# A change to a kernel

A Trainium2 kernel in Tile. Each change is traced through the code before it is run; then its result is given, and at the end why.

## The inputs

The reference program's inputs, by name, type and shape:

~~~text
L0_attn_x: float32 [1, 2048, 512]
L0_attn_ln1_g: float32 [512]
L0_attn_ln1_b: float32 [512]
L0_attn_ln2_g: float32 [512]
L0_attn_ln2_b: float32 [512]
L0_attn_tm_decay: float32 [512]
L0_attn_tm_first: float32 [512]
L0_attn_tm_mk: float32 [1, 1, 512]
L0_attn_tm_mv: float32 [1, 1, 512]
L0_attn_tm_mr: float32 [1, 1, 512]
L0_attn_Wk: float32 [512, 512]
L0_attn_Wv: float32 [512, 512]
L0_attn_Wr: float32 [512, 512]
L0_attn_Wo: float32 [512, 512]
L0_attn_cm_mk: float32 [1, 1, 512]
L0_attn_cm_mr: float32 [1, 1, 512]
L0_attn_Wkey: float32 [2048, 512]
L0_attn_Wval: float32 [512, 2048]
L0_attn_Wcr: float32 [512, 512]
L0_ffn_w_gate_up: float32 [4096, 512]
L0_ffn_w_down: float32 [512, 2048]
~~~

## The kernel

This version passes the check below.

~~~python
from collections import deque
from contextlib import ExitStack
import concourse.bass as bass
import concourse.tile as tile
from concourse import mybir
from concourse._compat import with_exitstack
from concourse.masks import make_identity
F32 = mybir.dt.float32
AF = mybir.ActivationFunctionType
ALU = mybir.AluOpType
I32 = mybir.dt.int32
SYNC = mybir.DependencyInfo(mybir.DependencyClass.Sync, mybir.DependencyReason.SCHED_ONLY)
P = 128
H = 512
NC = H // P
TB = 512
NT = TB // P
HB = TB // 2
EPS = 1e-5
PLAIN = 2
WAIT = 5
STEP = 1.72
SHARE = 0.88
WARM = 44
PP0 = -1e38
LN1G, LN1B, LN2G, LN2B, FIRST, MK, MV, MR, CK, CR = range(10)
NVEC = 10
WK, WV, WR, WO, WCR = range(5)
WKEY = 5
WVAL = 9
WG = 13
WU = 17
WDN = 21
NW = 25
A11, A12, A22, A21, S1, S2, S3, S4 = range(8)
B11, B12, B21, B22, T1, T2, T4 = range(7)
T3 = B12
@with_exitstack
def rwkv_ffn_kernel(
    ctx: ExitStack,
    tc: tile.TileContext,
    x: bass.AP,
    vecs: bass.AP,
    w: bass.AP,
    out: bass.AP,
):
    nc = tc.nc
    ntok = x.shape[0]
    NB = ntok // TB
    x_t = x.rearrange("(b t p) h -> b p t h", t=NT, p=P)
    out_t = out.rearrange("(b t p) h -> b p t h", t=NT, p=P)
    const = ctx.enter_context(tc.tile_pool(name="const", bufs=1))
    wring = ctx.enter_context(tc.tile_pool(name="wring", bufs=12))
    tokp = ctx.enter_context(tc.tile_pool(name="tokp", bufs=5))
    htp = ctx.enter_context(tc.tile_pool(name="htp", bufs=2))
    opp = ctx.enter_context(tc.tile_pool(name="opp", bufs=3))
    qp = ctx.enter_context(tc.tile_pool(name="qp", bufs=36))
    prep = ctx.enter_context(tc.tile_pool(name="prep", bufs=6))
    small = ctx.enter_context(tc.tile_pool(name="small", bufs=3))
    ps = ctx.enter_context(tc.tile_pool(name="ps", bufs=8, space=bass.MemoryType.PSUM))
    dram = ctx.enter_context(tc.tile_pool(name="dram", bufs=1, space=bass.MemoryType.DRAM))
    def q_tile(name):
        return qp.tile([P, 2, HB], F32, tag="q", name=name)
    def tok_tile(name):
        return tokp.tile([P, NT, H], F32, tag="tok", name=name)
    def bank():
        return ps.tile([P, 2, HB], F32, tag="ps", name="ps")
    sums = [
        dram.tile([4, P, 2, HB], F32, tag=f"sum{n}", name=f"sum{n}") for n in range(NW)
    ]
    latest = []
    def paced(load):
        if latest:
            tc.add_manual_dep(load.ins, latest[0], SYNC, reason="pace")
    def raw_quarters(n, eng):
        raw = []
        for k in range(4):
            t = wring.tile([P, 2, HB], F32, tag="w", name="w")
            eng.dma_start(t, w[n, k])
            raw.append(t)
        return raw
    def prepare(n, pool):
        raw = []
        for k in range(4):
            tag = "q" if pool is qp else "raw"
            t = pool.tile([P, 2, HB], F32, tag=tag, name=tag)
            paced(nc.gpsimd.dma_start(t, w[n, k]))
            raw.append(t)
        yield 1
        a11, a12, a22, a21 = raw
        for k, o, i0, i1, op in (
            (0, a22, a21, a22, ALU.add),
            (2, a21, a11, a21, ALU.subtract),
            (1, a11, a22, a11, ALU.subtract),
            (3, a12, a12, a11, ALU.subtract),
        ):
            tt(o, i0, i1, op)
            nc.gpsimd.dma_start(sums[n][k], o)
            yield
    def weight(n, q):
        if q >= 4:
            need_sums(n)
        t = wring.tile([P, 2, HB], F32, tag="w", name="w")
        nc.sync.dma_start(t, w[n, q] if q < 4 else sums[n][q - 4])
        return t
    def load_x(b, queues=None):
        t = tok_tile("x")
        for k in range(NT):
            eng = queues[k] if queues else nc.sync
            paced(eng.dma_start(t[:, k, :], x_t[b][:, k, :]))
        return t
    spent = [0.0]
    slack = [0.0]
    put_off = deque()
    background = deque()
    def cost(n, fixed=0.135, per=0.00107):
        spent[0] += max(0.17, fixed + per * n)
    def later(fn, ticks=1):
        put_off.append([ticks - 1, fn])
    def flush():
        while put_off:
            put_off.popleft()[1]()
    def run_one(wait):
        ready, gen, name = background[0]
        if ready is not None and not ready():
            assert not wait, name
            return False
        try:
            r = next(gen)
        except StopIteration:
            background.popleft()
            finished.add(name)
            return True
        return wait or r is None
    finished = set()
    preps = deque()
    credit = [0.0, 0.0]
    def prep_one():
        item = preps[0]
        if item[1] > 0:
            return False
        try:
            if next(item[2]) is not None:
                item[1] = WAIT
        except StopIteration:
            preps.popleft()
            finished.add(("sums", item[0]))
            if len(preps) > 1 and item[3] > 1:
                begin(preps[1])
            elif preps:
                begin(preps[0])
        return True
    def begin(item):
        if not item[4]:
            item[4] = True
            next(item[2])
            item[1] = WAIT
    def prepare_all(ns, pool, depth):
        empty = not preps
        for n in ns:
            preps.append([n, 0, prepare(n, pool), depth, False])
        if empty:
            for item in list(preps)[:depth]:
                begin(item)
    def need_sums(n):
        while ("sums", n) not in finished:
            begin(preps[0])
            preps[0][1] = 0
            prep_one()
    def due():
        for item in put_off:
            item[0] -= 1
        while put_off and put_off[0][0] < 0:
            put_off.popleft()[1]()
    def tick(length=STEP):
        for item in preps:
            item[1] -= 1
        slack[0] = max(min(slack[0] + SHARE * length - spent[0], 2.5), -2.5)
        spent[0] = 0.0
        credit[0] = min(credit[0] + credit[1], 2.0)
        while slack[0] > 0 and (background or preps):
            go = False
            if preps and credit[0] >= 1 and prep_one():
                credit[0] -= 1
                go = True
            elif background:
                go = run_one(False)
            slack[0] -= spent[0]
            spent[0] = 0.0
            if not go:
                break
    def push(name, gen, ready=None):
        background.append((ready, gen, name))
    def urgent(name, gen):
        background.appendleft((None, gen, name))
    def need(name):
        while name not in finished:
            run_one(True)
        slack[0] = min(slack[0], 0.0)
        spent[0] = 0.0
    vec = const.tile([P, NVEC, NC], F32, name="vec")
    nc.scalar.dma_start(vec, vecs)
    xin = {0: load_x(0, (nc.sync, nc.scalar, nc.sync, nc.scalar))}
    first = {WK: raw_quarters(WK, nc.sync)}
    first[WR] = raw_quarters(WR, nc.scalar)
    first[WV] = raw_quarters(WV, nc.sync)
    ident = const.tile([P, P], F32, name="ident")
    make_identity(nc, ident)
    warm = const.tile([P, 1], F32, name="warm")
    nc.vector.memset(warm, 0.0)
    nc.scalar.activation(warm, warm, AF.Exp)
    pt = ps.tile([P, 2, HB], F32, tag="ps", name="warm")
    for _ in range(WARM):
        nc.tensor.transpose(pt[:, 0, 0:P], ident, ident)
    onem = const.tile([P, 5, NC], F32, name="onem")
    nfirst = const.tile([P, NC], F32, name="nfirst")
    def constants():
        nc.vector.tensor_scalar(onem, vec[:, MK : CR + 1, :], -1.0, 1.0, ALU.mult, ALU.add)
        nc.vector.tensor_scalar(nfirst, vec[:, FIRST, :], -1.0, PP0, ALU.mult, ALU.add)
    carry = {}
    for s in "ab":
        carry[s] = const.tile([P, NC, 1], F32, name=f"carry_{s}")
        nc.vector.memset(carry[s], 0.0)
    def vcol(row, c):
        return vec[:, row, c : c + 1]
    def size(ap):
        n = 1
        for d in ap.shape[1:]:
            n *= d
        return n
    def tt(out, a, b, op):
        nc.vector.tensor_tensor(out, a, b, op)
        cost(size(out))
    def ts(out, *args):
        nc.vector.tensor_scalar(out, *args)
        cost(size(out), 0.1, 0.00085)
    def stt(out, *args):
        nc.vector.scalar_tensor_tensor(out, *args)
        cost(size(out))
    def moments(src, mv):
        for t in range(NT):
            st = small.tile([P, 6], F32, tag="st", name="st")
            nc.vector.bn_stats(st, src[:, t, :])
            nc.vector.bn_aggr(mv[:, t, :], st)
            cost(512)
            cost(0)
            yield
    def rsqrt(v, y, n):
        a = small.tile([P, n], F32, tag=f"a{n}", name="a")
        yi = y.bitcast(I32)
        ts(yi, v.bitcast(I32), 1, None, ALU.logical_shift_right)
        ts(yi, yi, -1.0, float(0x5F3759DF), ALU.mult, ALU.add)
        yield
        for _ in range(3):
            stt(a, y, -0.5, y, ALU.mult, ALU.mult)
            tt(a, a, v, ALU.mult)
            stt(y, a, 1.5, y, ALU.add, ALU.mult)
            yield
    def scaled(src, dst, mv, rstd):
        for t in range(NT):
            ts(
                dst[:, t, :],
                src[:, t, :],
                mv[:, t, 0:1],
                rstd[:, t : t + 1],
                ALU.subtract,
                ALU.mult,
            )
            yield
    def transposed(h, evacuate):
        for c in range(NC):
            pt = bank()
            flat = pt.rearrange("p a b -> p (a b)")
            for t in range(NT):
                nc.tensor.transpose(
                    flat[:, t * P : (t + 1) * P], h[:, t, c * P : (c + 1) * P], ident
                )
            evacuate(c, flat)
            spent[0] += 0.4
            yield
    def shifted_norm(s, h, hT, g, b, then=None):
        nc.vector.tensor_copy(hT[:, :, 0:1], carry[s])
        cost(0)
        def evacuate(c, pt):
            nc.scalar.activation(
                hT[:, c, 1:], pt, AF.Identity, bias=vcol(b, c), scale=vcol(g, c)
            )
            if then is not None:
                then(c)
        yield from transposed(h, evacuate)
        yield 1
        nc.vector.tensor_copy(carry[s], hT[:, :, TB : TB + 1])
        cost(0)
    def sums_of(B):
        for o, i0, i1 in (T1, B12, B11), (T2, B22, T1), (T4, B21, T2), (T3, B22, B12):
            tt(B[o], B[i0], B[i1], ALU.subtract)
            yield
    live_ops = [0]
    def op_free():
        return live_ops[0] < 3
    def op_tile(name):
        assert op_free(), name
        live_ops[0] += 1
        m = opp.tile([P, 7, 2, HB], F32, tag="op", name=name)
        return m, [m[:, k] for k in range(7)]
    def op_done():
        live_ops[0] -= 1
    def mix(key, hT, row, plain=False, at_once=False):
        m, B = op_tile("mix")
        ops[key] = B
        def dst(c):
            k = c // 2
            return m[:, 2 * k : 2 * k + 2, c % 2, :]
        def shifted(c):
            nc.scalar.activation(
                dst(c),
                hT[:, c, 0:TB].rearrange("p (j t) -> p j t", j=2),
                AF.Copy,
                scale=onem[:, row - MK, c : c + 1],
            )
        def mixed(c):
            stt(
                dst(c),
                hT[:, c, 1:].rearrange("p (j t) -> p j t", j=2),
                vcol(row, c),
                dst(c),
                ALU.mult,
                ALU.add,
            )
        if at_once:
            return lambda c: (shifted(c), mixed(c))
        return mix_steps(B, shifted, mixed, plain)
    def mix_steps(B, shifted, mixed, plain):
        shifted(0)
        shifted(1)
        yield 1
        for c in range(NC):
            mixed(c)
            if c + 2 < NC:
                shifted(c + 2)
            yield
        if not plain:
            yield from sums_of(B)
    held = []
    def release():
        while held:
            held.pop(0)()
            tick()
    def pop_held():
        if held:
            held.pop(0)()
            tick()
    def unit(weights, Bs, sink, by_token, done=None, free=None, final=False):
        acc, tmp = {}, {}
        last = len(weights) - 1
        def product(z, a, b, first, between=None):
            if first:
                acc[z] = bank()
            pz = acc[z]
            wt = [weight(n, a) for n in weights]
            for g, wg in enumerate(wt):
                act = Bs[g][b]
                for m in range(2):
                    for k in range(2):
                        lo = slice(m * P, (m + 1) * P)
                        lhsT = act[:, k, lo] if by_token else wg[:, k, lo]
                        rhs = wg[:, k, :] if by_token else act[:, k, :]
                        mm = nc.tensor.matmul(
                            pz[:, m, :],
                            lhsT=lhsT,
                            rhs=rhs,
                            start=first and g == 0 and m == 0 and k == 0,
                            stop=g == last and k == 1,
                            skip_group_check=True,
                        )
                latest[:] = [mm.ins.name]
                due()
                if g < last:
                    tick()
                    if between is not None and g > 0:
                        between()
        def snapshot(name):
            tmp[name] = q_tile(name)
            nc.scalar.copy(tmp[name], acc["z"])
        def add(z, name):
            tt(tmp[name], acc[z], tmp[name], ALU.add)
        def step1():
            product("z", A11, B11, True, pop_held)
            snapshot("s1")
        def step2():
            product("v", A12, B21, True)
            add("v", "s1")
            sink(0, 0, tmp["s1"])
        def step3():
            product("z", S2, T2, False)
            snapshot("u2")
        def step4():
            product("x", S4, B22, True)
        def step5():
            product("z", S1, T1, False)
            snapshot("u4")
            def rest():
                add("x", "u4b")
                sink(0, 1, tmp["u4b"])
            def both():
                tt(tmp["u2"], tmp["u2"], tmp["u4"], ALU.subtract)
                tmp["u4b"] = tmp["u4"]
                rest()
            later(both, 1)
        def step6():
            product("z", S3, T3, False)
            sink(1, 1, acc["z"])
        def step7():
            if final:
                sink(1, 0, tmp["u2"])
                product("z", A22, T4, False)
                sink(1, 0, acc["z"], True)
                return
            product("z", A22, T4, False)
            add("z", "u2")
            sink(1, 0, tmp["u2"])
            if free is not None:
                free()
            if done is not None:
                later(done, 2)
        order = (step1, step2, None, step3, step4, None, step5)
        if last > 0:
            order = (step1, step4, step3, step2, step5)
        for s in order:
            if s is None:
                pop_held()
            else:
                s()
                tick()
        held.extend((step6, step7))
    def plain_unit(n, B, sink, by_token, done=None, free=None, chunks_first=False):
        wq = first.pop(n, None) or raw_quarters(n, nc.sync)
        acc = {}
        quads = [(i, j) for i in range(2) for j in range(2)]
        if chunks_first:
            order = [(kc, [q]) for kc in range(NC) for q in quads]
        else:
            order = [(kc, [q]) for q in quads for kc in range(NC)]
        for kc, qs in order:
            kb, k = divmod(kc, 2)
            for i, j in qs:
                if kc == 0:
                    acc[i, j] = bank()
                act = B[(B11, B12, B21, B22)[2 * kb + j]]
                wg = wq[(A11, A12, A21, A22)[2 * i + kb]]
                for m in range(2):
                    lo = slice(m * P, (m + 1) * P)
                    mm = nc.tensor.matmul(
                        acc[i, j][:, m, :],
                        lhsT=act[:, k, lo] if by_token else wg[:, k, lo],
                        rhs=wg[:, k, :] if by_token else act[:, k, :],
                        start=kc == 0 and m == 0,
                        stop=kc == NC - 1,
                        skip_group_check=True,
                    )
                latest[:] = [mm.ins.name]
                if kc % 2 == 1:
                    due()
                if kc == NC - 1:
                    sink(i, j, acc[i, j])
                if kc % 2 == 1:
                    tick()
        if free is not None:
            free()
        if done is not None:
            later(done, 2)
    def product_of(b, n, name, sink, by_token, done=None, free=op_done):
        if (b, name) not in ops:
            flush()
        need((b, name))
        B = ops.pop((b, name))
        if b < PLAIN and n <= WO:
            plain_unit(n, B, sink, by_token, done, free, b == 0 and name == "k")
        else:
            unit([n], [B], sink, by_token, done, free)
    x1s, ops, hTs = {}, {}, {}
    def residual(b, xb, mv, rstd):
        shift = small.tile([P, NT], F32, tag="shift", name="shift")
        tt(shift, mv[:, :, 0], rstd, ALU.mult)
        ts(shift, shift, -1.0, None, ALU.mult)
        x1 = tok_tile("x1")
        x1s[b] = x1
        for t in range(NT):
            nc.scalar.activation(
                x1[:, t, :],
                xb[:, t, :],
                AF.Identity,
                bias=shift[:, t : t + 1],
                scale=rstd[:, t : t + 1],
            )
            spent[0] += 0.4
            yield
    def time_norm(b):
        xb = xin.pop(b)
        mv = small.tile([P, NT, 2], F32, tag="mv", name="mv")
        yield from moments(xb, mv)
        var = small.tile([P, 2 * NT], F32, tag="var2", name="var2")
        ts(var[:, :NT], mv[:, :, 1], EPS, None, ALU.add)
        ts(var[:, NT:], mv[:, :, 1], 1.0 + EPS, EPS * EPS, ALU.mult, ALU.add)
        two = small.tile([P, 2 * NT], F32, tag="two", name="two")
        yield from rsqrt(var, two, 2 * NT)
        rstd, both = two[:, :NT], two[:, NT:]
        h = tok_tile("h")
        yield from scaled(xb, h, mv, both)
        hT = htp.tile([P, NC, TB + 1], F32, tag="hT", name="hT_a")
        hTs[b, "a"] = hT
        tails[b] = residual(b, xb, mv, rstd)
        if b == 0:
            constants()
            then = mix((0, "k"), hT, MK, True, True)
            finished.add((0, "k"))
            yield from shifted_norm("a", h, hT, LN1G, LN1B, then)
        else:
            yield 1
            yield from shifted_norm("a", h, hT, LN1G, LN1B)
    tails = {}
    def push_residual(b):
        def run():
            yield from tails.pop(b)
        push(("x1", b), run())
    def time_mix(b, name):
        row = {"k": MK, "r": MR, "v": MV}[name]
        yield from mix((b, name), hTs[b, "a"], row, b < PLAIN)
    def push_mix(b, name, gen):
        push((b, name), gen, op_free)
    qs = {}
    def k_unit(b):
        q = qs[b] = {}
        def sink(i, j, c):
            r = q_tile("r")
            for o in range(2):
                n = 2 * i + o
                nc.scalar.activation(
                    r[:, o, :], c[:, o, :], AF.Relu, bias=nfirst[:, n : n + 1], scale=-1.0
                )
            e = q_tile("e")
            q[i, j] = e
            nc.scalar.activation(e, r, AF.Exp, scale=-1.0)
            nc.scalar.activation(r, r, AF.Exp)
            later(lambda: stt(e, e, 0.5, r, ALU.mult, ALU.mult), 2)
        product_of(b, WK, "k", sink, False)
    def r_unit(b):
        q = qs[b]
        def sink(i, j, c):
            sg = q_tile("sg")
            nc.scalar.activation(sg, c, AF.Tanh, scale=0.5)
            later(lambda: stt(q[i, j], sg, 1.0, q[i, j], ALU.add, ALU.mult), 1)
        product_of(b, WR, "r", sink, False)
    def hidden_sums(key, q, plain=False):
        B = {B11: q[0, 0], B12: q[0, 1], B21: q[1, 0], B22: q[1, 1]}
        ops[key] = B
        if plain:
            finished.add(key)
        else:
            for t in (T1, T2, T4):
                B[t] = q_tile("t")
            urgent(key, sums_of(B))
    def v_unit(b):
        q = qs[b]
        def sink(i, j, c):
            tt(q[i, j], c, q[i, j], ALU.mult)
        def done():
            hidden_sums((b, "g"), q, b < PLAIN)
        product_of(b, WV, "v", sink, False, done)
    def block_view(t, i, j):
        return t[:, 2 * j : 2 * j + 2, i * HB : (i + 1) * HB]
    def out_unit(b):
        need(("x1", b))
        def sink(i, j, c):
            v = block_view(x1s[b], i, j)
            tt(v, c, v, ALU.add)
        product_of(b, WO, "g", sink, True, free=None)
    gates = {}
    def channel_norm(b):
        x1 = x1s[b]
        mv = small.tile([P, NT, 2], F32, tag="mv", name="mv")
        yield from moments(x1, mv)
        var = small.tile([P, NT], F32, tag="var", name="var")
        ts(var, mv[:, :, 1], EPS, None, ALU.add)
        rstd = small.tile([P, NT], F32, tag="rstd", name="rstd")
        yield from rsqrt(var, rstd, NT)
        h = tok_tile("h")
        yield from scaled(x1, h, mv, rstd)
        hT = htp.tile([P, NC, TB + 1], F32, tag="hT", name="hT_b")
        hTs[b, "b"] = hT
        yield 1
        yield from shifted_norm("b", h, hT, LN2G, LN2B)
    def channel_mix(b, name):
        yield from mix((b, name), hTs[b, "b"], {"cr": CR, "ck": CK}[name])
    def gate_unit(b):
        def sink(i, j, c):
            s = q_tile("sr")
            nc.scalar.activation(s, c, AF.Tanh, scale=0.5)
            gates[b, i, j] = s
        product_of(b, WCR, "cr", sink, True)
    def up_unit(b, g):
        s = {}
        def sink(i, j, c):
            t = q_tile("s")
            nc.scalar.activation(t, c, AF.Silu)
            s[i, j] = t
        unit(
            [WKEY + g],
            [ops[b, "ck"]],
            sink,
            False,
            lambda: hidden_sums((b, g), s),
            op_done if g == 3 else None,
        )
    resid = [dram.tile([P, NT, H], F32, tag=f"res{b}", name=f"res{b}") for b in range(NB)]
    class Lazy:
        def __init__(self, key):
            self.key = key
        def __getitem__(self, b):
            while self.key not in ops:
                assert put_off, self.key
                flush()
            if b in (T1, T2, T3, T4):
                while self.key not in finished:
                    run_one(True)
            return ops[self.key][b]
    def down_unit(b):
        def sink(i, j, c):
            s = gates.pop((b, i, j))
            stt(s, s, 1.0, c, ALU.add, ALU.mult)
            v = block_view(x1s[b], i, j)
            stt(v, s, 0.5, v, ALU.mult, ALU.add)
        def done():
            nc.sync.dma_start(resid[b], x1s.pop(b))
        unit([WVAL + g for g in range(4)], [Lazy((b, g)) for g in range(4)], sink, True, done)
    rs = {}
    loads = {}
    def load_resid(b):
        r = tok_tile("resid")
        paced(nc.sync.dma_start(r, resid[b]))
        loads[b] = r, load_x(b)
    def ffn_in(b):
        r, xr = loads.pop(b)
        for t in range(NT):
            tt(r[:, t, :], r[:, t, :], xr[:, t, :], ALU.add)
            yield
        rs[b] = r
        mv = small.tile([P, NT, 2], F32, tag="mv", name="mv")
        yield from moments(r, mv)
        var = small.tile([P, NT], F32, tag="var", name="var")
        ts(var, mv[:, :, 1], EPS, None, ALU.add)
        rstd = small.tile([P, NT], F32, tag="rstd", name="rstd")
        yield from rsqrt(var, rstd, NT)
        z = tok_tile("z")
        yield from scaled(r, z, mv, rstd)
        m, B = op_tile("zT")
        ops[b, "z"] = B
        yield 1
        def evacuate(c, pt):
            k = c // 2
            nc.scalar.copy(
                m[:, 2 * k : 2 * k + 2, c % 2, :], pt.rearrange("p (j t) -> p j t", j=2)
            )
        yield from transposed(z, evacuate)
        yield 1
        yield from sums_of(B)
    gated = {}
    def ffn_gate(b, g):
        s = gated[b, g] = {}
        def sink(i, j, c):
            t = q_tile("s")
            nc.scalar.activation(t, c, AF.Silu)
            s[i, j] = t
        unit([WG + g], [ops[b, "z"]], sink, False)
    def ffn_up(b, g):
        s = gated.pop((b, g))
        def sink(i, j, c):
            tt(s[i, j], c, s[i, j], ALU.mult)
        unit(
            [WU + g],
            [ops[b, "z"]],
            sink,
            False,
            lambda: hidden_sums((b, "f", g), s),
            op_done if g == 3 else None,
        )
    def ffn_down(b):
        final = b == NB - 1
        def sink(i, j, c, last=False):
            v = block_view(rs[b], i, j)
            tt(v, c, v, ALU.add)
            if final and (i, j) == (1, 0) and not last:
                return
            eng = nc.sync if final else nc.gpsimd
            eng.dma_start(
                out_t[b][:, 2 * j : 2 * j + 2, i * HB : (i + 1) * HB],
                rs[b][:, 2 * j : 2 * j + 2, i * HB : (i + 1) * HB],
            )
        unit(
            [WDN + g for g in range(4)],
            [Lazy((b, "f", g)) for g in range(4)],
            sink,
            True,
            final=final,
        )
    early = [WCR] + [WKEY + g for g in range(4)] + [WVAL + g for g in range(4)]
    late = [n + g for g in range(4) for n in (WG, WU)] + [WDN + g for g in range(4)]
    ctx.enter_context(
        tc.manual_schedule(
            engines={mybir.EngineType.PE, mybir.EngineType.DVE, mybir.EngineType.Activation}
        )
    )
    push("norm0", time_norm(0))
    need("norm0")
    for n in "rv":
        push_mix(0, n, time_mix(0, n))
    push_residual(0)
    credit[1] = 0.5
    k_unit(0)
    prepare_all(early, qp, 2)
    xin[1] = load_x(1)
    push("norm1", time_norm(1))
    for n in "krv":
        push_mix(1, n, time_mix(1, n))
    push_residual(1)
    r_unit(0)
    v_unit(0)
    k_unit(1)
    out_unit(0)
    push("normb0", channel_norm(0))
    push_mix(0, "cr", channel_mix(0, "cr"))
    push_mix(0, "ck", channel_mix(0, "ck"))
    r_unit(1)
    v_unit(1)
    prepare_all((WK, WR, WV, WO), prep, 1)
    for b in range(NB):
        nxt = b + 2 < NB
        if nxt:
            xin[b + 2] = load_x(b + 2)
        if b == NB - 1:
            load_resid(0)
        gate_unit(b)
        if b + 1 < NB:
            out_unit(b + 1)
        need((b, "ck"))
        if nxt:
            push(f"norm{b + 2}", time_norm(b + 2))
        for g in range(4):
            up_unit(b, g)
            if b == 1 and g == 0:
                prepare_all(late, prep, 1)
                credit[1] = 0.33
            if g == 0:
                if nxt:
                    push_mix(b + 2, "k", time_mix(b + 2, "k"))
                    push_residual(b + 2)
                    push_mix(b + 2, "r", time_mix(b + 2, "r"))
                if b + 1 < NB:
                    push(f"normb{b + 1}", channel_norm(b + 1))
                if nxt:
                    push_mix(b + 2, "v", time_mix(b + 2, "v"))
                if b + 1 < NB:
                    push_mix(b + 1, "cr", channel_mix(b + 1, "cr"))
                    push_mix(b + 1, "ck", channel_mix(b + 1, "ck"))
        if b == NB - 1:
            push(("ffn", 0), ffn_in(0), op_free)
        down_unit(b)
        if nxt:
            for n, u in (("k", k_unit), ("r", r_unit), ("v", v_unit)):
                u(b + 2)
    for b in range(NB):
        for g in range(4):
            if b == 0 or g > 0:
                need(("ffn", b))
                ffn_gate(b, g)
            if g == 0 and b + 1 < NB:
                load_resid(b + 1)
            ffn_up(b, g)
            if g == 1 and b + 1 < NB:
                push(("ffn", b + 1), ffn_in(b + 1), op_free)
        if b + 1 < NB:
            need(("ffn", b + 1))
            ffn_gate(b + 1, 0)
        ffn_down(b)
    release()
    flush()
def _layout(inputs):
    import numpy as np
    def get(name):
        return np.asarray(inputs["L0_" + name])
    x = np.ascontiguousarray(get("attn_x").reshape(-1, H))
    names = ["ln1_g", "ln1_b", "ln2_g", "ln2_b", "tm_first", "tm_mk", "tm_mv", "tm_mr", "cm_mk", "cm_mr"]
    vecs = np.stack([get("attn_" + n).reshape(NC, P).T for n in names], axis=1)
    gu = get("ffn_w_gate_up")
    half = gu.shape[0] // 2
    gate, up = gu[:half], gu[half:]
    key, val, down = get("attn_Wkey"), get("attn_Wval"), get("ffn_w_down")
    blocks = [get("attn_" + n) for n in ("Wk", "Wv", "Wr", "Wo", "Wcr")]
    blocks += [key[j * H : (j + 1) * H] for j in range(4)]
    blocks += [val[:, j * H : (j + 1) * H] for j in range(4)]
    blocks += [gate[j * H : (j + 1) * H] for j in range(4)]
    blocks += [up[j * H : (j + 1) * H] for j in range(4)]
    blocks += [down[:, j * H : (j + 1) * H] for j in range(4)]
    def quarter(m, i, j):
        q = m[i * HB : (i + 1) * HB, j * HB : (j + 1) * HB]
        return q.T.reshape(2, P, HB).transpose(1, 0, 2)
    w = np.stack(
        [
            np.stack([quarter(m, i, j) for i, j in ((0, 0), (0, 1), (1, 1), (1, 0))])
            for m in blocks
        ]
    )
    return {"x": x, "vecs": np.ascontiguousarray(vecs), "w": np.ascontiguousarray(w)}
def kernel(**inputs):
    import concourse.bacc as bacc
    from concourse.bass_utils import run_bass_kernel_spmd
    shape = tuple(inputs["L0_attn_x"].shape)
    nc = bacc.Bacc("TRN2", target_bir_lowering=False, num_devices=1)
    arrays, args = {}, []
    for name, a in _layout(inputs).items():
        arrays[f"in_{name}"] = a
        args.append(
            nc.dram_tensor(f"in_{name}", a.shape, mybir.dt.from_np(a.dtype), kind="ExternalInput").ap()
        )
    o = nc.dram_tensor("out_0", arrays["in_x"].shape, F32, kind="ExternalOutput").ap()
    with tile.TileContext(nc) as tc:
        rwkv_ffn_kernel(tc, *args, o)
    r = run_bass_kernel_spmd(nc, [arrays], core_ids=[0])
    return r.results[0]["out_0"].reshape(shape)
~~~

## The check

Each version is built for the chip and then run in the instruction-level simulator with its race detector on. The run must end, and the outputs must be finite and agree with the reference within bounds. A version can fail by a data race, a semaphore race, a deadlock, NaN or inf, wrong values, a read of memory that it has not written, or a refusal by the build. The simulator fills memory that was never written with NaN and refuses most reads of bytes that still belong to an earlier tile. Tile gives a tile its slot at its first write; tiles of one tag take their slots in the order in which the code first writes them, while other ready work may be reordered; a deadlock over slots is found when the kernel is built. The race detector takes semaphore waits and drains, with what follows from them, as order. Queue order serves between TensorE's matmuls and transposes, except in the row-tile case below; on another engine it does not order a compute instruction's write after an earlier compute instruction's read, whatever the distance. It also counts as data races, when nothing orders them, two engines on one PSUM bank and 32-partition quadrant, reads included; two matmuls from different row tiles of one tiling mode into one bank and quadrant; and two Pool instructions in which different Q7 cores both read or both write the same 16 partitions, the cores being counted from each operand's start partition. A wait on an engine's compute instruction covers its earlier compute instructions. Most reads of SBUF or PSUM bytes last written under another tensor's name are refused, padding included.

## Change 1, to the kernel above

~~~diff
--- before.py
+++ after.py
@@ -120,18 +120,27 @@
     def flush():
         while put_off:
             put_off.popleft()[1]()
+    def step(item, wait):
+        try:
+            r = next(item[1])
+        except StopIteration:
+            background.remove(item)
+            finished.add(item[2])
+            return True
+        return True if wait or r is None else None
     def run_one(wait):
-        ready, gen, name = background[0]
-        if ready is not None and not ready():
-            assert not wait, name
-            return False
-        try:
-            r = next(gen)
-        except StopIteration:
-            background.popleft()
-            finished.add(name)
-            return True
-        return wait or r is None
+        blocked = False
+        for item in list(background)[:3]:
+            ready = item[0]
+            if ready is not None and not item[3]:
+                if blocked or not ready():
+                    blocked = True
+                    continue
+                item[3] = True
+            if step(item, wait):
+                return True
+        assert not wait
+        return False
     finished = set()
     preps = deque()
     credit = [0.0, 0.0]
@@ -190,9 +199,9 @@
             if not go:
                 break
     def push(name, gen, ready=None):
-        background.append((ready, gen, name))
+        background.append([ready, gen, name, False])
     def urgent(name, gen):
-        background.appendleft((None, gen, name))
+        background.appendleft([None, gen, name, False])
     def need(name):
         while name not in finished:
             run_one(True)
@@ -238,7 +247,7 @@
         nc.vector.scalar_tensor_tensor(out, *args)
         cost(size(out))
     def moments(src, mv):
-        for t in range(NT):
+        for t in range(src.shape[1]):
             st = small.tile([P, 6], F32, tag="st", name="st")
             nc.vector.bn_stats(st, src[:, t, :])
             nc.vector.bn_aggr(mv[:, t, :], st)
@@ -278,15 +287,13 @@
             evacuate(c, flat)
             spent[0] += 0.4
             yield
-    def shifted_norm(s, h, hT, g, b, then=None):
+    def shifted_norm(s, h, hT, g, b):
         nc.vector.tensor_copy(hT[:, :, 0:1], carry[s])
         cost(0)
         def evacuate(c, pt):
             nc.scalar.activation(
                 hT[:, c, 1:], pt, AF.Identity, bias=vcol(b, c), scale=vcol(g, c)
             )
-            if then is not None:
-                then(c)
         yield from transposed(h, evacuate)
         yield 1
         nc.vector.tensor_copy(carry[s], hT[:, :, TB : TB + 1])
@@ -302,11 +309,12 @@
         assert op_free(), name
         live_ops[0] += 1
         m = opp.tile([P, 7, 2, HB], F32, tag="op", name=name)
-        return m, [m[:, k] for k in range(7)]
+        return m, {k: m[:, k] for k in range(7)}
     def op_done():
         live_ops[0] -= 1
-    def mix(key, hT, row, plain=False, at_once=False):
+    def mix(key, hT, row, plain=False):
         m, B = op_tile("mix")
+        B["key"] = key
         ops[key] = B
         def dst(c):
             k = c // 2
@@ -327,10 +335,6 @@
                 ALU.mult,
                 ALU.add,
             )
-        if at_once:
-            return lambda c: (shifted(c), mixed(c))
-        return mix_steps(B, shifted, mixed, plain)
-    def mix_steps(B, shifted, mixed, plain):
         shifted(0)
         shifted(1)
         yield 1
@@ -339,6 +343,7 @@
             if c + 2 < NC:
                 shifted(c + 2)
             yield
+        finished.add(B["key"])
         if not plain:
             yield from sums_of(B)
     held = []
@@ -438,7 +443,7 @@
         acc = {}
         quads = [(i, j) for i in range(2) for j in range(2)]
         if chunks_first:
-            order = [(kc, [q]) for kc in range(NC) for q in quads]
+            order = [(kc, [(i, j)]) for j in range(2) for kc in range(NC) for i in range(2)]
         else:
             order = [(kc, [q]) for q in quads for kc in range(NC)]
         for kc, qs in order:
@@ -469,39 +474,49 @@
             free()
         if done is not None:
             later(done, 2)
+    class Lazy:
+        def __init__(self, key, plain=False):
+            self.key = key
+            self.sums = () if plain else (T1, T2, T3, T4)
+        def __getitem__(self, b):
+            while self.key not in ops:
+                assert put_off, self.key
+                flush()
+            if b in self.sums:
+                while (*self.key, "t") not in finished:
+                    run_one(True)
+            return ops[self.key][b]
     def product_of(b, n, name, sink, by_token, done=None, free=op_done):
         if (b, name) not in ops:
             flush()
-        need((b, name))
-        B = ops.pop((b, name))
-        if b < PLAIN and n <= WO:
+        plain = b < PLAIN and n <= WO
+        B = Lazy((b, name), plain)
+        if name != "g":
+            need((b, name))
+        if plain:
             plain_unit(n, B, sink, by_token, done, free, b == 0 and name == "k")
         else:
             unit([n], [B], sink, by_token, done, free)
     x1s, ops, hTs = {}, {}, {}
-    def residual(b, xb, mv, rstd):
-        shift = small.tile([P, NT], F32, tag="shift", name="shift")
-        tt(shift, mv[:, :, 0], rstd, ALU.mult)
-        ts(shift, shift, -1.0, None, ALU.mult)
+    def residual(b, xb, cols):
         x1 = tok_tile("x1")
         x1s[b] = x1
-        for t in range(NT):
-            nc.scalar.activation(
-                x1[:, t, :],
-                xb[:, t, :],
-                AF.Identity,
-                bias=shift[:, t : t + 1],
-                scale=rstd[:, t : t + 1],
-            )
+        for t, (mean, scale) in enumerate(cols):
+            shift = small.tile([P, 1], F32, tag="shift", name="shift")
+            stt(shift, mean, -1.0, scale, ALU.mult, ALU.mult)
+            nc.scalar.activation(x1[:, t, :], xb[:, t, :], AF.Identity, bias=shift, scale=scale)
             spent[0] += 0.4
             yield
+    def affine(var, mv):
+        n = mv.shape[1]
+        ts(var[:, :n], mv[:, :, 1], EPS, None, ALU.add)
+        ts(var[:, n : 2 * n], mv[:, :, 1], 1.0 + EPS, EPS * EPS, ALU.mult, ALU.add)
     def time_norm(b):
         xb = xin.pop(b)
         mv = small.tile([P, NT, 2], F32, tag="mv", name="mv")
         yield from moments(xb, mv)
         var = small.tile([P, 2 * NT], F32, tag="var2", name="var2")
-        ts(var[:, :NT], mv[:, :, 1], EPS, None, ALU.add)
-        ts(var[:, NT:], mv[:, :, 1], 1.0 + EPS, EPS * EPS, ALU.mult, ALU.add)
+        affine(var, mv)
         two = small.tile([P, 2 * NT], F32, tag="two", name="two")
         yield from rsqrt(var, two, 2 * NT)
         rstd, both = two[:, :NT], two[:, NT:]
@@ -509,25 +524,74 @@
         yield from scaled(xb, h, mv, both)
         hT = htp.tile([P, NC, TB + 1], F32, tag="hT", name="hT_a")
         hTs[b, "a"] = hT
-        tails[b] = residual(b, xb, mv, rstd)
-        if b == 0:
-            constants()
-            then = mix((0, "k"), hT, MK, True, True)
-            finished.add((0, "k"))
-            yield from shifted_norm("a", h, hT, LN1G, LN1B, then)
-        else:
-            yield 1
-            yield from shifted_norm("a", h, hT, LN1G, LN1B)
+        tails[b] = residual(b, xb, [(mv[:, t, 0:1], rstd[:, t : t + 1]) for t in range(NT)])
+        yield 1
+        yield from shifted_norm("a", h, hT, LN1G, LN1B)
+    def first_norm():
+        xb = xin.pop(0)
+        hT = htp.tile([P, NC, TB + 1], F32, tag="hT", name="hT_a")
+        hTs[0, "a"] = hT
+        h = tok_tile("h")
+        m, B = op_tile("mix")
+        ops[0, "k"] = B
+        finished.add((0, "k"))
+        nc.vector.tensor_copy(hT[:, :, 0:1], carry["a"])
+        cols = []
+        for j in range(2):
+            mv = small.tile([P, 2, 2], F32, tag="mv", name="mv")
+            for _ in moments(xb[:, 2 * j : 2 * j + 2, :], mv):
+                pass
+            var = small.tile([P, 4], F32, tag="var2", name="var2")
+            affine(var, mv)
+            two = small.tile([P, 4], F32, tag="two", name="two")
+            for _ in rsqrt(var, two, 4):
+                pass
+            for t in range(2):
+                cols.append((mv[:, t, 0:1], two[:, t : t + 1]))
+                ts(
+                    h[:, 2 * j + t, :],
+                    xb[:, 2 * j + t, :],
+                    mv[:, t, 0:1],
+                    two[:, 2 + t : 3 + t],
+                    ALU.subtract,
+                    ALU.mult,
+                )
+            if j == 0:
+                constants()
+            at = slice(j * HB, (j + 1) * HB)
+            after = slice(j * HB + 1, (j + 1) * HB + 1)
+            for c in range(NC):
+                pt = bank()
+                for t in range(2):
+                    nc.tensor.transpose(
+                        pt[:, 0, t * P : (t + 1) * P],
+                        h[:, 2 * j + t, c * P : (c + 1) * P],
+                        ident,
+                    )
+                nc.scalar.activation(
+                    hT[:, c, after],
+                    pt[:, 0, :],
+                    AF.Identity,
+                    bias=vcol(LN1B, c),
+                    scale=vcol(LN1G, c),
+                )
+                d = m[:, 2 * (c // 2) + j, c % 2, :]
+                nc.scalar.activation(d, hT[:, c, at], AF.Copy, scale=onem[:, 0, c : c + 1])
+                stt(d, hT[:, c, after], vcol(MK, c), d, ALU.mult, ALU.add)
+            yield
+        tails[0] = residual(0, xb, cols)
+        nc.vector.tensor_copy(carry["a"], hT[:, :, TB : TB + 1])
     tails = {}
     def push_residual(b):
         def run():
             yield from tails.pop(b)
-        push(("x1", b), run())
+        push(("x1", b), run(), lambda: f"norm{b}" in finished)
     def time_mix(b, name):
         row = {"k": MK, "r": MR, "v": MV}[name]
         yield from mix((b, name), hTs[b, "a"], row, b < PLAIN)
     def push_mix(b, name, gen):
-        push((b, name), gen, op_free)
+        norm = f"normb{b}" if name in ("cr", "ck") else f"norm{b}"
+        push((b, name, "t"), gen, lambda: norm in finished and op_free())
     qs = {}
     def k_unit(b):
         q = qs[b] = {}
@@ -554,12 +618,10 @@
     def hidden_sums(key, q, plain=False):
         B = {B11: q[0, 0], B12: q[0, 1], B21: q[1, 0], B22: q[1, 1]}
         ops[key] = B
-        if plain:
-            finished.add(key)
-        else:
+        if not plain:
             for t in (T1, T2, T4):
                 B[t] = q_tile("t")
-            urgent(key, sums_of(B))
+            urgent((*key, "t"), sums_of(B))
     def v_unit(b):
         q = qs[b]
         def sink(i, j, c):
@@ -606,24 +668,13 @@
             s[i, j] = t
         unit(
             [WKEY + g],
-            [ops[b, "ck"]],
+            [Lazy((b, "ck"))],
             sink,
             False,
             lambda: hidden_sums((b, g), s),
             op_done if g == 3 else None,
         )
     resid = [dram.tile([P, NT, H], F32, tag=f"res{b}", name=f"res{b}") for b in range(NB)]
-    class Lazy:
-        def __init__(self, key):
-            self.key = key
-        def __getitem__(self, b):
-            while self.key not in ops:
-                assert put_off, self.key
-                flush()
-            if b in (T1, T2, T3, T4):
-                while self.key not in finished:
-                    run_one(True)
-            return ops[self.key][b]
     def down_unit(b):
         def sink(i, j, c):
             s = gates.pop((b, i, j))
@@ -662,6 +713,7 @@
                 m[:, 2 * k : 2 * k + 2, c % 2, :], pt.rearrange("p (j t) -> p j t", j=2)
             )
         yield from transposed(z, evacuate)
+        finished.add((b, "z"))
         yield 1
         yield from sums_of(B)
     gated = {}
@@ -671,14 +723,14 @@
             t = q_tile("s")
             nc.scalar.activation(t, c, AF.Silu)
             s[i, j] = t
-        unit([WG + g], [ops[b, "z"]], sink, False)
+        unit([WG + g], [Lazy((b, "z"))], sink, False)
     def ffn_up(b, g):
         s = gated.pop((b, g))
         def sink(i, j, c):
             tt(s[i, j], c, s[i, j], ALU.mult)
         unit(
             [WU + g],
-            [ops[b, "z"]],
+            [Lazy((b, "z"))],
             sink,
             False,
             lambda: hidden_sums((b, "f", g), s),
@@ -710,8 +762,10 @@
             engines={mybir.EngineType.PE, mybir.EngineType.DVE, mybir.EngineType.Activation}
         )
     )
-    push("norm0", time_norm(0))
-    need("norm0")
+    for _ in first_norm():
+        pass
+    finished.add("norm0")
+    slack[0] = spent[0] = 0.0
     for n in "rv":
         push_mix(0, n, time_mix(0, n))
     push_residual(0)
@@ -763,7 +817,7 @@
                     push_mix(b + 1, "cr", channel_mix(b + 1, "cr"))
                     push_mix(b + 1, "ck", channel_mix(b + 1, "ck"))
         if b == NB - 1:
-            push(("ffn", 0), ffn_in(0), op_free)
+            push((0, "z", "t"), ffn_in(0), op_free)
         down_unit(b)
         if nxt:
             for n, u in (("k", k_unit), ("r", r_unit), ("v", v_unit)):
@@ -771,15 +825,15 @@
     for b in range(NB):
         for g in range(4):
             if b == 0 or g > 0:
-                need(("ffn", b))
+                need((b, "z"))
                 ffn_gate(b, g)
             if g == 0 and b + 1 < NB:
                 load_resid(b + 1)
             ffn_up(b, g)
             if g == 1 and b + 1 < NB:
-                push(("ffn", b + 1), ffn_in(b + 1), op_free)
+                push((b + 1, "z", "t"), ffn_in(b + 1), op_free)
         if b + 1 < NB:
-            need(("ffn", b + 1))
+            need((b + 1, "z"))
             ffn_gate(b + 1, 0)
         ffn_down(b)
     release()
~~~

### Trace

1. The diff, in order.
- `step`/`run_one`: the background queue is now scanned three items deep, with a sticky started flag `item[3]`.
- `push`/`urgent`: items become four-element lists.
- `moments`: trip count is `src.shape[1]`.
- `shifted_norm`: `then` removed.
- `op_tile`: B is a dict; `mix` adds `B["key"]` and marks the key finished before the sums. `at_once` and `mix_steps` removed.
- `plain_unit`: the `chunks_first` order is j, kc, i.
- `Lazy` moves up, gains `plain`, and waits on `(*key, "t")`. `product_of` uses it and no longer pops `ops`.
- `residual`: per-column shift `[P,1]`, tag `shift`. `affine` factored out.
- `first_norm`: new, two halves; touches tok, hT, op, mv, var2, two, a4 and the ps banks.
- Ready tests now include the norm names. `hidden_sums`, `up_unit` and the ffn units use the new keys.

2. `step`. `background.remove(item)` compares lists; distinct generators differ, so only the right entry goes. The loop walks a copied list, and no generator calls `push`, `tick` or `Lazy`, so none is re-entered. With `wait`, the first runnable item returns True.

3. Can a wait reach `assert not wait`? For `(b,"k","t")`, the mix has already started. Any ready-tested item ahead of it must have started too, since `blocked` stops later ones; items without a test can run. Urgent items go left and run first. The needed item is reached.

4. Can a norm sit hidden behind three blocked mixes? In iteration 0 the list is norm2, k2, x1_2, r2, normb1, v2, cr1, ck1. norm2 leads its mixes. With ck0 live, k2 and r2 make three ops, normb1 runs without a test, and v2 waits for `op_done` from `up_unit(0,3)`, popped within `down_unit(0)`. Then v2 starts, and cr1 and ck1 follow as `k_unit(2)` and `r_unit(2)` free theirs. `need((2,"k"))` comes after k2 can start.

5. `op_tile` asserts `op_free()`. A mix allocates on its first `next`, directly after the test. `ffn_in` tests early and allocates after `scaled`. Can another op be taken in between? All mixes were started by `need((b,"ck"))` in the last block, and nothing else allocates. At most ck and z are live, so the assert holds.

6. hT has two slots: hT_a(0), hT_a(1), then hT_b(0) on slot 0. normb0 needs only the slot of hT_a(0), whose mixes r0 and v0 are emitted by then. norm2 takes the slot of hT_a(1) after `v_unit(1)`. normb1 takes that of hT_b(0) after `need((0,"ck"))`. No writer waits for a reader emitted later on its own engine.

7. tok has five slots. Around norm2: x1_0, x1_1, xin2, h2, x1_2, which is five. Can hb1 come before x1_2? With list k2, x1_2, r2, normb1, the fourth is outside the window; after k2 leaves, x1_2 is first and always steps first. Even reversed, h2 is dead once norm2 ends, leaving five. At `load_resid(0)`: the two last x1 tiles, resid, x and hb make at most five.

8. small has three slots per tag. `first_norm` holds two `mv` and two `two` tiles until `residual(0)`; norm1 adds a third of each. normb0 is pushed after `out_unit(0)`, which did `need(("x1", 0))`. Three suffice. `shift` is consumed at once by its activation. var2 and two of `[P,4]` share tags with `[P,8]`, and every column read is written by `affine` or `rsqrt`.

9. `first_norm` by hand. j=0: moments of columns 0 and 1, `affine` fills var[0:2] and var[2:4], and h[:,0:2] uses `two[:, 2 + t : 3 + t]`, the combined factor. Transposes write 256 columns of one bank. The activation writes hT columns 1..256, `d` reads 0..255, and column 0 came from `carry["a"]`, memset earlier. j=1: columns 257..512 written, 256..511 read, column 256 from j=0. `d = m[:, 2 * (c // 2) + j, c % 2, :]` equals the old `dst(c)` layout. `constants()` precedes the first `onem` read, and row 0 is MK. Carry is updated from column TB at the end. All accesses are to pool tiles, so PE, ACT and DVE get waits; only ACT reads the bank after PE.

10. Residual algebra: `mean * -1 * rstd` as bias, rstd as scale, as before. The saved `two[:, t]` is the rstd half. `tails[0]` is set before any push.

11. `plain_unit` reordered: for j=0, kc=0 allocates acc[0,0] and acc[1,0], each with `start` only at m==0; m=1 writes other columns whose bits are clear and overwrites. The Trainium skill's PSUM page gives this rule: start clears the whole bank's bits over the quadrants, and clear bits mean overwrite. One group per bank, sink at kc==3, so it holds.

12. `T3 = B12`. Could a raw B12 be read after the in-place difference, or T3 before it? `unit` reads index 1 only as T3, and `self.sums` contains it, so it waits for the sums. In plain use `sums` is empty, and neither the mix nor `hidden_sums` runs sums for b < 2. WCR is 4 > WO, so "cr" takes the unit path with sums on.

13. B11 and B21 may now be read by the PE before the sums are emitted. Every `mixed(c)` is emitted before `finished.add(B["key"])`, and the sums write only T1, T2, T4 and B12. z is marked after `transposed`, so all four blocks are written. A background step emitted inside `product` may place transposes mid-group, but in another bank.

14. Keys: `ops` is no longer popped, but each `(b,name)` is unique. For "g" the `need` is gone; `flush()` runs `done` if the key is missing, and `gate_unit` pops the held steps of `v_unit` first. Urgent names `(b,g,"t")` and `(b,"f",g,"t")` match what `Lazy` forms. `free` comes in step7, after T3 and T4 are used.

15. Carries: norm1 may finish late, but norm2 is pushed much later; the same holds for normb0 and normb1. Each "carry" copy precedes the next read.

16. q has 36 slots. A down unit holds about 16 s, 12 t, 4 gates and a few tmp tiles, close to 36. Early preparations hold up to eight more if they still run. Their pace follows `slack`, which this change shifts slightly; about 100 ticks at credit 0.5 cover the roughly 45 steps before `down_unit(0)`. The exact count cannot be formed on paper, so this stays a residual risk.

17. Weighing: no fault was found. The riskiest new access is the PE reading op blocks before the sums, closed by `if b in self.sums:` with its wait on `(*self.key, "t")`. A slot deadlock in q or tok is the main remaining risk. The forecast is a pass.

Verdict before the run: it passes the check (chance of passing: 82 in 100).

### Result

The version passed the check.

## Why change 1 passed

A near version read memory that it had not written, or went out of bounds:

~~~text
RuntimeError: Attempt to read data for sbuf tensor hT_a_539 (id: 82) accessed memory that's uninitialized
~~~

From that version to this one:

~~~diff
--- before.py
+++ after.py
@@ -131,10 +131,8 @@
     def run_one(wait):
         blocked = False
-        assert background or not wait
         for item in list(background)[:3]:
             ready = item[0]
             if ready is not None and not item[3]:
                 if blocked or not ready():
-                    assert not wait, item[2]
                     blocked = True
                     continue
@@ -142,4 +140,5 @@
             if step(item, wait):
                 return True
+        assert not wait
         return False
     finished = set()
@@ -587,10 +586,11 @@
         def run():
             yield from tails.pop(b)
-        push(("x1", b), run())
+        push(("x1", b), run(), lambda: f"norm{b}" in finished)
     def time_mix(b, name):
         row = {"k": MK, "r": MR, "v": MV}[name]
         yield from mix((b, name), hTs[b, "a"], row, b < PLAIN)
     def push_mix(b, name, gen):
-        push((b, name, "t"), gen, op_free)
+        norm = f"normb{b}" if name in ("cr", "ck") else f"norm{b}"
+        push((b, name, "t"), gen, lambda: norm in finished and op_free())
     qs = {}
     def k_unit(b):
@@ -765,4 +765,5 @@
     for _ in first_norm():
         pass
+    finished.add("norm0")
     slack[0] = spent[0] = 0.0
     for n in "rv":
~~~

The place most likely to break is the new scan in `run_one`. A step that yields 1 makes `step` return None when `wait` is false, so the loop goes on to the next item. `time_norm` stores `hTs[b, "a"] = hT`, then does `yield 1` before `shifted_norm` emits any write of hT. The next items are that block's mixes, whose `shifted(0)` reads `hT[:, c, 0:TB]`.

The line that holds is `push((b, name, "t"), gen, lambda: norm in finished and op_free())`: the mix stays blocked until its norm has ended. `finished.add("norm0")` supplies the name for block 0, whose norm runs outside the queue.

The near version pushed mixes with `op_free` alone, and its message names uninitialized `hT_a_539`. That is likely block 1's hT_a, since block 0's is emitted whole by `first_norm`. In the old `run_one` only `background[0]` could run, so queue order gave this protection. The rule comes from the code: Tile orders a read only after writes already emitted. The residual's new test holds it back in the same way, though `tails[b]` and all that it reads are already there at the norm's `yield 1`.

On a chip. No chip run of this version is shown, and a pass in the simulator leaves that open.

The trace in hindsight. The forecast was right, but the decisive guard was not traced. Step 1 lists "Ready tests now include the norm names" and step 4 says "norm2 leads its mixes"; neither asks whether a mix can step after the norm's `yield 1`. Step 17 names the PE reading op blocks before the sums as the riskiest access, while the near run failed on hT.

Recounted: step 16's 45 preparation steps are 9 weights times 5, and its down unit holds 16 + 12 + 4 = 32 q tiles before temporaries. Its figure of about 100 ticks is a guess. The pass settles the doubts about slot deadlock in q and tok for the build that was run.

To carry over. When a queue of generators that ran only its head is changed to look past it, check for each later item which buffers the earlier ones must have written before it, and find the ready test that now states what the order used to give.
